# A change to a kernel

A Trainium2 kernel in raw Bass for eight cores. Each change is traced through the code before it is run; then its result is given, and at the end why.

## The inputs

From the reference program:

~~~python
kernel_name = 'mk_sandwich_d1_jaxref_1024_9f56c7'
def setup_inputs(seed: int = 0):
    np.random.seed(seed)
    _w = jnp.asarray
    def _L0_attn_setup():
        import jax, jax.numpy as jnp
        import numpy as np
        EPS = 1e-06
        def _phi(x):
            return jax.nn.elu(x) + 1.0
        key = jax.random.key(seed)
        k1, k2, k3, k4, k5 = jax.random.split(key, 5)
        B, S, H, Dh = (4, 4096, 16, 64)
        E = H * Dh
        query = jax.random.normal(k1, (B, S, E), dtype=jnp.float32)
        scale = 1.0 / np.sqrt(Dh)
        Wq = jax.random.normal(k2, (H, Dh, Dh), dtype=jnp.float32) * scale
        Wk = jax.random.normal(k3, (H, Dh, Dh), dtype=jnp.float32) * scale
        Wv = jax.random.normal(k4, (H, Dh, Dh), dtype=jnp.float32) * scale
        Wo = jax.random.normal(k5, (E, E), dtype=jnp.float32) * (1.0 / np.sqrt(E))
        return {'query': query, 'Wq': Wq, 'Wk': Wk, 'Wv': Wv, 'Wo': Wo}
    _L0_attn_in = _L0_attn_setup()
    def _L0_ffn_setup():
        import jax, jax.numpy as jnp
        import numpy as np
        D_MODEL = 1024
        key = jax.random.key(seed)
        k_x, k_w, k_a1, k_a2 = jax.random.split(key, 4)
        x = jax.random.normal(k_x, (4, 2048, D_MODEL), dtype=jnp.float32)
        weight = jax.random.normal(k_w, (D_MODEL, D_MODEL), dtype=jnp.float32) * 0.02
        aux_weight1 = jax.random.normal(k_a1, (D_MODEL, D_MODEL), dtype=jnp.float32) * 0.02
        aux_weight2 = jax.random.normal(k_a2, (D_MODEL, D_MODEL), dtype=jnp.float32) * 0.02
        bias = jnp.zeros((D_MODEL,), dtype=jnp.float32)
        return {'x': x, 'weight': weight, 'aux_weight1': aux_weight1, 'aux_weight2': aux_weight2, 'bias': bias}
    _L0_ffn_in = _L0_ffn_setup()
    _d = {
        "L0_attn_query": _L0_attn_in["query"],
        "L0_attn_Wq": _L0_attn_in["Wq"],
        "L0_attn_Wk": _L0_attn_in["Wk"],
        "L0_attn_Wv": _L0_attn_in["Wv"],
        "L0_attn_Wo": _L0_attn_in["Wo"],
        "L0_ffn_weight": _L0_ffn_in["weight"],
        "L0_ffn_aux_weight1": _L0_ffn_in["aux_weight1"],
        "L0_ffn_aux_weight2": _L0_ffn_in["aux_weight2"],
        "L0_ffn_bias": _L0_ffn_in["bias"],
    }
    _x0 = _d["L0_attn_query"]
    _d["L0_attn_query"] = jax.random.normal(jax.random.fold_in(jax.random.key(seed), 1), (16, 2048, 1024), dtype=_x0.dtype)
    del _x0
    return _d
~~~

## The kernel

This version passes the check below. Parts that the changes do not touch are left out, as marked.

~~~python
import numpy as np
import concourse.bass as bass
import concourse.mybir as mybir
from concourse.bass_utils import run_bass_kernel_spmd
from contextlib import ExitStack
F32 = mybir.dt.float32
BF16 = mybir.dt.bfloat16
AF = mybir.ActivationFunctionType
ALU = mybir.AluOpType
D = 1024
NCH = 8
NCORES = 8
SEQ_PER_CORE = 2
SEQLEN = 2048
NT = SEQLEN // 128
NG = SEQ_PER_CORE * NT
ROWS = SEQ_PER_CORE * SEQLEN
EPS_LN = 1e-5
EPS_ATTN = 1e-6
ALPHA = 0.125
B0 = 24
SLOTS = B0 + NG + 3
# ... lines 23 to 28 stand in the diff
    return T - 2 if B0 + 6 <= T < B0 + 10 else None
def q_at(T):
    s = T - B0
    if 11 <= T < 23:
# ... lines 33 to 36 left out
def den_at(T):
    s = T - B0
    if T == 17:
        return 0
    return s // 4 + 1 if s % 4 == 0 and 0 <= s <= 24 else None
def scale_at(T):
    s = T - B0
    if T in (21, 22):
        return 0, T - 21
    return (s // 4 + 1, s % 4 - 2) if 0 <= s < 28 and s % 4 >= 2 else None
def kv_at(T):
    s = T - B0
    if T < B0:
# ... lines 50 to 52 left out
def b_tile(T):
    return T - B0 if B0 <= T < B0 + NG else None
def b_tiles(T):
    s = T - B0
    if s == NG - 2:
        return [NG - 2, NG - 1]
    return [s] if 0 <= s < NG - 2 else []
def build_nc():
    nc = bass.Bass("TRN2", target_bir_lowering=False)
    x_d = nc.dram_tensor("x", [ROWS, D], F32, kind="ExternalInput").ap()
    wq_d = nc.dram_tensor("wq", [128, D], F32, kind="ExternalInput").ap()
    wk_d = nc.dram_tensor("wk", [128, D], F32, kind="ExternalInput").ap()
    wv_d = nc.dram_tensor("wv", [128, D], F32, kind="ExternalInput").ap()
    wo_d = nc.dram_tensor("wo", [D, D], F32, kind="ExternalInput").ap()
    wt_d = nc.dram_tensor("wt", [D, D], F32, kind="ExternalInput").ap()
    a1_d = nc.dram_tensor("a1", [D, D], F32, kind="ExternalInput").ap()
    a2_d = nc.dram_tensor("a2", [D, D], F32, kind="ExternalInput").ap()
    bias_d = nc.dram_tensor("bias", [1, D], F32, kind="ExternalInput").ap()
    eye_d = nc.dram_tensor("eye", [128, 128], F32, kind="ExternalInput").ap()
    y_d = nc.dram_tensor("y", [ROWS, D], F32, kind="ExternalOutput").ap()
    rden_d = nc.dram_tensor("rden_scratch", [NG // 4, 16, 512], BF16).ap()
    A = nc.alloc_sbuf_tensor
    wq_b = A("wq_b", [128, D], BF16)
    wk_b = A("wk_b", [128, D], BF16)
    wv_b = A("wv_b", [128, D], BF16)
    eye_f = A("eye_f", [128, 128], F32)
    eye_b = A("eye_b", [128, 128], BF16)
# ... lines 80 to 85 left out
    a2_b = big_aq[:, 0:NCH * D]
# ... lines 87 to 90 left out
    x1_b = [late[:, i * D:(i + 1) * D] for i in range(5)]
    t_b = [late[:, (5 + i) * D:(6 + i) * D] for i in range(2)]
    xn2_b = [big_aq[:, (14 + i) * D:(15 + i) * D] for i in range(2)]
    xn2t_b = [A(f"xn2t_b{i}", [128, D], BF16) for i in range(2)]
    xa_b = [first.bitcast(F32)[:, i * D:(i + 1) * D] for i in range(3)]
    xn_b = [first[:, (6 + i) * D:(7 + i) * D] for i in range(2)] + [A("xn_b2", [128, D], BF16)[:]]
    xb_b = [A(f"xb_b{i}", [128, D], F32) for i in range(3)]
# ... lines 98 to 101 left out
    rdbc_b = A("rdbc_b", [128, NCH * 512], BF16)
    junk_b = A("junk_b", [128, D], BF16)
    bias_b = xb_b[(NSTAGE + 1) % 3]
# ... lines 105 to 110 left out
    ones_b = A("ones_b", [128, 2], BF16)
    warm_s = A("warm_s", [128, 1], F32)
    pw_s = A("pw_s", [128, 1], F32)
    epsa_s = A("epsa_s", [128, 1], F32)
# ... lines 115 to 120 stand in the diff
    r1_s = [A(f"r1_s{i}", [128, 1], F32) for i in range(2)]
    ss_s = [A(f"ss_s{i}", [128, 4], F32) for i in range(2)]
    r2_s = [A(f"r2_s{i}", [128, 1], F32) for i in range(2)]
    r3_s = [A(f"r3_s{i}", [128, 1], F32) for i in range(2)]
    mb3_s = [A(f"mb3_s{i}", [128, 1], F32) for i in range(2)]
    r4_s = [A(f"r4_s{i}", [128, 1], F32) for i in range(2)]
    mb4_s = [A(f"mb4_s{i}", [128, 1], F32) for i in range(2)]
    PS_K = nc.alloc_psum_tensor("PS_K", [128, D], F32)
    PS_G = nc.alloc_psum_tensor("PS_G", [128, D], F32)
# ... lines 130 to 143 stand in the diff
    def rows(g):
        return slice(g * 128, (g + 1) * 128)
    with ExitStack() as st:
        def sem(name):
            return st.enter_context(nc.semaphore(name))
        s_xa = [sem(f"xa_loaded{i}") for i in range(3)]
# ... lines 150 to 157 stand in the diff
        g_const = sem("pool_const")
        g_s = sem("pool_small")
        g_xn = sem("pool_xn")
        g_w = sem("pool_weight_centred")
        g_r2 = sem("pool_r2")
# ... lines 163 to 181 stand in the diff
        a_rk = sem("act_relu_k")
        a_ex = sem("act_exp_k")
        a_rl = sem("act_relu_q")
        a_eq = sem("act_exp_q")
        a_gt = sem("act_gt")
        a_kvt = sem("act_kvt")
        a_kv = sem("act_kv_half")
        a_den = sem("act_den")
        a_s2 = sem("act_ss2")
        a_s3 = sem("act_ss3")
# ... lines 192 to 197 stand in the diff
        p_kvt = sem("pe_kvt")
        p_qp = sem("pe_q_piece")
        p_pp = sem("pe_p_piece")
        p_kv = sem("pe_kv_half")
        p_q = sem("pe_q")
        p_d = sem("pe_den")
        p_a = sem("pe_a")
        p_h = sem("pe_h")
        st.enter_context(nc.allow_low_precision(
            "deliberate bf16 matmul-operand casts; fp32 accumulation and elementwise math"))
        st.enter_context(nc.allow_non_contiguous_dma("broadcasts and small spreads"))
        block = st.enter_context(nc.Block())
        def xb_index(g):
            return NSTAGE + 2 + g
        def wait_xb(e, n):
            e.wait_ge(s_xb[n % 3], 16 * (n // 3 + 1))
# ... lines 214 to 216 left out
        def _(e):
            def load_first():
                e.dma_start(out=eye_f[:], in_=eye_d).then_inc(s_w["eye"], 16)
                e.dma_start(out=xb_b[0][:], in_=wk_d).then_inc(s_xb[0], 16)
            def stage(n):
                if n >= 3:
                    e.wait_ge(g_w, n - 2)
                elif n == 2:
                    e.wait_ge(v_w, 2)
                src, i = wt_d if n < NCH else wo_d, n + 1
                e.dma_start(out=xb_b[i % 3][:], in_=src[rows(n % NCH), :]).then_inc(s_xb[i % 3], 16)
            def load_bias():
                e.wait_ge(g_w, NSTAGE - 2)
                e.dma_start(out=bias_b[:], in_=bias_d.broadcast_to([128, D])
                            ).then_inc(s_xb[(NSTAGE + 1) % 3], 16)
            def load_b(g):
                n = xb_index(g)
                if g < 2:
                    e.wait_ge(g_w, NSTAGE - 1 + g)
                elif g == 2:
                    e.wait_ge(v_p, 2 * NCH)
# ... lines 238 to 257 stand in the diff
                    e.wait_ge(v_rd, b)
                e.dma_start(out=den_r[:], in_=den_s.rearrange("h (a b) -> h a b", b=64)
                            ).then_inc(s_den, 16)
            def keep(b):
# ... lines 262 to 270 stand in the diff
            for T in range(-1, SLOTS):
                s = T - B0
# ... lines 273 to 283 stand in the diff
                    load_bias()
                if T in (NSTAGE, NSTAGE + 1):
# ... lines 286 to 298 stand in the diff
        def _(e):
            n_small = [0]
            def small(inst):
                inst.then_inc(g_s, 1)
                n_small[0] += 1
            def settle():
                e.wait_ge(g_s, n_small[0])
            def load(name, dst, src):
                e.dma_start(out=dst, in_=src).then_inc(s_w[name], 16)
            def big(name, dst, src):
                load(name, dst.rearrange("p (c n) -> p c n", c=NCH),
                     src.rearrange("(c p) n -> p c n", p=128))
            def rstd(k, dst, var, scale):
                ve = ve_s[:, k:k + 1]
                small(e.tensor_scalar(ve, var, scale, float(EPS_LN), ALU.mult, ALU.add))
                settle()
                return e.tensor_tensor(dst, ve, pw_s[:], ALU.pow)
            def norm1(g):
                j = g % 2
                e.wait_ge(v_ag, g + 1)
                small(rstd(0, r1_s[j][:], ag_s[j][:, 1:2], 1.0))
                small(e.tensor_scalar(nm1_s[:, g:g + 1], ag_s[j][:, 0:1], -1.0, 0.0,
                                      ALU.mult, ALU.add))
                settle()
                wait_xa(e, g)
                if g >= 3:
                    e.wait_ge(p_g, g - 2)
                e.tensor_scalar(xn_b[g % 3], xa_b[g % 3], nm1_s[:, g:g + 1], r1_s[j][:],
# ... lines 327 to 334 stand in the diff
                e.tensor_scalar(chunk(dst, n % NCH, D), xb_b[(n + 1) % 3][:], nw_s[j][:], 1.0,
                                ALU.add, ALU.mult).then_inc(g_w, 1)
            def rstd4(g):
                j = g % 2
                e.wait_ge(a_s4, g + 1)
                if g >= 2:
                    e.wait_ge(v_y, g - 1)
                rstd(3, r4_s[j][:], ss_s[j][:, 3:4], 1.0 / D ** 3).then_inc(g_r4, 1)
            def shift4(g):
                j = g % 2
                e.wait_ge(g_r4, g + 1)
                small(e.tensor_scalar(mb4_s[j][:], ss_s[j][:, 2:3], r4_s[j][:], -1.0 / D,
                                      ALU.mult, ALU.mult))
                settle()
                e.wait_ge(a_s3, g + 1)
# ... lines 350 to 355 stand in the diff
                if g >= 2:
                    e.wait_ge(v_x1, g - 1)
                if g:
                    e.wait_ge(g_r2, g)
                rstd(1, r2_s[j][:], ss_s[j][:, 0:1], 1.0 / D).then_inc(g_r2, 1)
            def norm3(g):
                j = g % 2
                e.wait_ge(a_s3, g + 1)
                small(rstd(2, r3_s[j][:], ss_s[j][:, 1:2], 1.0 / D))
                settle()
                small(e.tensor_scalar(mb3_s[j][:], nm1_s[:, g:g + 1], r3_s[j][:], float(ALPHA),
# ... lines 367 to 381 stand in the diff
                s = T - B0
                if T < B0 and k_tile(T + 1) is not None:
# ... lines 384 to 394 stand in the diff
                for g in b_tiles(T)[:1]:
# ... lines 396 to 422 stand in the diff
                i.then_inc(p_k, 1)
                k_free[0] = (a_ex, g + 1)
            def gram(g):
                t = g % NT
                e.wait_ge(v_kf, g + 1)
                if g == NT:
                    e.wait_ge(v_gz, 1)
                for c in range(NCH):
                    for k in range(2):
                        hs = slice(c * 128 + 64 * k, c * 128 + 64 * (k + 1))
                        mm(PS_G[64 * k:64 * (k + 1), c * 64:(c + 1) * 64], kf_b[g % 2][:, hs],
                           xn_b[g % 3][:, hs], t == 0 and c == 0, t == NT - 1)
                for c in range(NCH):
                    i = mm(PS_G[:, 512 + c:513 + c], chunk(kf_b[g % 2], c), ones_b[:, 0:1],
                           t == 0 and c == 0, t == NT - 1)
                i.then_inc(p_g, 1)
# ... lines 439 to 445 stand in the diff
            def kv_t(seq):
                e.wait_ge(a_gt, seq + 1)
# ... lines 448 to 460 stand in the diff
                        e.wait_ge((a_kv, v_kv)[h], n)
                    mm(ps_kv[seq][:, h * 512:(h + 1) * 512], chunk(gt_b, c),
                       chunk(wo_b, c, D)[:, h * 512:(h + 1) * 512], True, True).then_inc(p_kv, 1)
            def q_half(i, h):
                if i == 0 and h == 0:
                    e.wait_ge(s_w["a1"], 16)
                    e.wait_ge(g_w, NCH)
                if i:
                    e.wait_ge(v_q, 2 * i - 1 + h)
                for k in range(NCH):
                    r = mm(PS_H[:, h * 512:(h + 1) * 512],
                           chunk(big_a1, k, D)[:, i * 128:(i + 1) * 128],
                           chunk(big_wt, k, D)[:, h * 512:(h + 1) * 512], k == 0, k == NCH - 1)
                r.then_inc(p_qp, 1)
            def p_half(i, h):
                if i == 0:
                    e.wait_ge(s_w["a2"], 16)
                    e.wait_ge(v_q, 2 * NCH)
                else:
                    e.wait_ge(v_p, 2 * i - 1 + h)
                for k in range(NCH):
                    r = mm(PS_H[:, h * 512:(h + 1) * 512],
                           chunk(q_b, k, D)[:, i * 128:(i + 1) * 128],
                           chunk(a2_b, k, D)[:, h * 512:(h + 1) * 512], k == 0, k == NCH - 1)
# ... lines 485 to 492 stand in the diff
                for c2 in range(2):
                    c = 2 * p + c2
                    r = mm(chunk(PS_K, c2, 512), chunk(wq_b, c),
                           xnt[:, c * SEQLEN + b * 512:c * SEQLEN + (b + 1) * 512], True, True)
                r.then_inc(p_q, 1)
                k_free[0] = (a_eq, i + 1)
            def den(b, s):
                e.wait_ge(v_qf, 4 * b + 4)
                e.wait_ge(v_gz, b // 4 + 1)
                if b == 0:
                    e.wait_ge(a_xt, NT)
                elif s < 3:
                    e.wait_ge(v_p, 2 * NCH)
                else:
                    e.wait_ge(a_t, s - 2)
                for c in range(NCH):
                    r = mm(ps_den(b), chunk(zblk_b, c, 16), chunk(qf_b[b % 3], c, 512),
                           c == 0, c == NCH - 1)
                r.then_inc(p_d, 1)
            def attend(g):
# ... lines 513 to 524 stand in the diff
                        r = mm(ps_att(g)[:, h * 512:(h + 1) * 512], qf_b[b % 3][:, lo:lo + 128],
# ... lines 526 to 534 stand in the diff
                        e.wait_ge(a_t, g - 1)
                    elif g == NG - 9:
# ... lines 537 to 558 stand in the diff
                if FIRST_Q <= T < FIRST_Q + NCH:
                    q_half(T - FIRST_Q, 0)
                if FIRST_P <= T < FIRST_P + NCH:
                    p_half(T - FIRST_P, 0)
                if T == 18 or s == 12:
# ... lines 564 to 581 stand in the diff
                    if k_tile(T) is not None:
                        k_feat(k_tile(T))
                    if last is not None:
                        gram(last)
                else:
                    if last is not None:
                        gram(last)
                    if k_tile(T) is not None:
                        k_feat(k_tile(T))
# ... lines 591 to 597 left out
        def _(e):
            def stats1(g):
                j = g % 2
                wait_xa(e, g)
                if g >= 2:
                    e.wait_ge(g_xn, g - 1)
                e.bn_stats(bn_s[j][:, 0:6], xa_b[g % 3][:, 0:512])
# ... lines 605 to 616 stand in the diff
                dst = chunk(qf_b[i // 4 % 3], i % 4, D)
                e.scalar_tensor_tensor(dst, exq_b[i % 2][:], 1.0, dst, ALU.min, ALU.add
                                       ).then_inc(v_qf, 1)
            def gram_out(seq):
                e.wait_ge(p_g, (seq + 1) * NT)
# ... lines 622 to 624 left out
                for k in range(2):
                    e.tensor_copy(
                        bass.AP(gblk_b, 64 * k * 1025, [[1024, 64], [128, NCH], [1, 64]]),
                        bass.AP(PS_G, 64 * k * 1024, [[1024, 64], [64, NCH], [1, 64]]))
                    i = e.tensor_copy(bass.AP(zblk_b, 64 * k * 128 + k, [[128, 64], [18, NCH]]),
                                      bass.AP(PS_G, 64 * k * 1024 + 512, [[1024, 64], [1, NCH]]))
                i.then_inc(v_gz, 1)
            def q_out(i, h):
                hs = slice(h * 512, (h + 1) * 512)
                e.wait_ge(p_qp, 2 * i + h + 1)
                e.tensor_copy(chunk(q_b, i, D)[:, hs], PS_H[:, hs]).then_inc(v_q, 1)
            def p_out(i, h):
                hs = slice(h * 512, (h + 1) * 512)
                e.wait_ge(p_pp, 2 * i + h + 1)
                if i == 0:
                    wait_xb(e, NSTAGE + 1)
                e.scalar_tensor_tensor(chunk(p_b, i, D)[:, hs], bias_b[:, hs], 1.0 / (ALPHA * D),
                                       PS_H[:, hs], ALU.mult, ALU.add).then_inc(v_p, 1)
            def kv_out(seq, c):
                e.wait_ge(p_kv, 2 * (seq * NCH + c) + 2)
                e.tensor_copy(chunk(kv_b[seq], c, D)[:, 512:1024], ps_kv[seq][:, 512:1024]
                              ).then_inc(v_kv, 1)
            def recip(b):
                e.wait_ge(s_den, 16 * (b + 1))
                if b:
                    e.wait_ge(s_rden, 16 * b)
                e.reciprocal(rden_r[:], den_r[:]).then_inc(v_rd, 1)
            def scale_q(b, half):
                e.wait_ge(s_rdbc, 32 * (b + 1))
                e.wait_ge(p_d, b + 1)
                for p in (2 * half, 2 * half + 1):
                    e.tensor_tensor(chunk(qf_b[b % 3], p, D), chunk(qf_b[b % 3], p, D),
                                    chunk(rdbc_b, p, D), ALU.mult).then_inc(v_q2, 1)
            def resid(g):
# ... lines 659 to 661 left out
                if g >= 5:
                    e.wait_ge(s_out[g % 5], 16 * (g // 5))
                e.scalar_tensor_tensor(x1_b[g % 5], ps_att(g)[:], r2_s[g % 2][:],
                                       xb_b[xb_index(g) % 3][:], ALU.mult, ALU.add
                                       ).then_inc(v_x1, 1)
            def finish(g):
                e.wait_ge(g_x1, g + 1)
# ... lines 669 to 674 stand in the diff
            e.wait_ge(s_w["eye"], 16)
            e.tensor_copy(eye_b[:], eye_f[:]).then_inc(v_w, 1)
            stats1(0)
            wait_xb(e, 0)
            e.tensor_copy(wk_b[:], xb_b[0][:]).then_inc(v_w, 1)
            e.wait_ge(v_const, 3)
            for T in range(SLOTS):
                s = T - B0
# ... lines 683 to 692 stand in the diff
                if FIRST_Q <= T < FIRST_Q + NCH:
                    q_out(T - FIRST_Q, 0)
                if FIRST_P <= T < FIRST_P + NCH:
# ... lines 696 to 705 stand in the diff
                    q_out(T - FIRST_Q, 1)
                if FIRST_P <= T < FIRST_P + NCH:
# ... lines 708 to 720 stand in the diff
                if len(q_at(T)) > 1:
                    qf(q_at(T)[1])
        @block.scalar
        def _(e):
            def load_a(g):
# ... lines 726 to 740 stand in the diff
                    e.wait_ge(*last_junk[0])
                return junk_b[:]
# ... lines 743 to 750 stand in the diff
                if n >= 2:
# ... lines 752 to 758 stand in the diff
                    e.wait_ge(p_g, g - 1)
                    e.wait_ge(v_kf, g - 1)
                e.activation(kf_b[g % 2][:], PS_K[:], AF.Relu).then_inc(a_rk, 1)
                e.activation(ex_b[g % 2][:], PS_K[:], AF.Exp).then_inc(a_ex, 1)
            def phi_q(i):
                b = i // 4
                e.wait_ge(p_q, i + 1)
                if b >= 3:
                    e.wait_ge(p_a, 4 * (b - 2))
                e.activation(chunk(qf_b[b % 3], i % 4, D), PS_K[:], AF.Relu).then_inc(a_rl, 1)
# ... lines 769 to 771 left out
            def gram_t_out(seq):
# ... lines 773 to 775 left out
                e.activation(gt_b[:], ps_gt[seq], AF.Copy).then_inc(a_gt, 1)
            def kv_t_out(seq):
                e.wait_ge(p_kvt, seq + 1)
                e.wait_ge(a_gt, seq + 1)
                e.activation(gt_b[:], ps_kv[seq][:], AF.Copy).then_inc(a_kvt, 1)
            def kv_out(seq, c):
                e.wait_ge(p_kv, 2 * (seq * NCH + c) + 1)
                if seq and c == 0:
                    e.wait_ge(p_g, NG)
                e.activation(chunk(kv_b[seq], c, D)[:, 0:512], ps_kv[seq][:, 0:512], AF.Copy
                             ).then_inc(a_kv, 1)
            def den_out(b):
# ... lines 788 to 790 left out
                e.activation(den_s[:], ps_den(b), AF.Identity, bias=epsa_s[0:16, :]
                             ).then_inc(a_den, 1)
            def tanh(g):
                j = g % 2
                e.wait_ge(p_h, g + 1)
                if g >= 2:
                    e.wait_ge(v_y, g - 1)
                e.activation(t_b[j], ps_ffn(g)[:], AF.Tanh, accum_out=ss_s[j][:, 2:3]).then_inc(a_t, 1)
            def square4(g):
                j = g % 2
                e.wait_ge(a_t, g + 1)
                if g >= 2:
                    e.wait_ge(g_r4, g - 1)
                e.activation(junk(), t_b[j], AF.Square, bias=ss_s[j][:, 2:3], scale=-float(D),
                             accum_out=ss_s[j][:, 3:4]).then_inc(a_s4, 1)
                last_junk[0] = (a_s4, g + 1)
            def square2(g):
# ... lines 808 to 811 left out
                e.activation(junk(), ps_att(g)[:], AF.Square, accum_out=ss_s[j][:, 0:1]
                             ).then_inc(a_s2, 1)
                last_junk[0] = (a_s2, g + 1)
            def square3(g):
                j = g % 2
                e.wait_ge(v_x1, g + 1)
                if g >= 2:
                    e.wait_ge(g_xn2, g - 1)
                e.activation(junk(), x1_b[g % 5], AF.Square, bias=nm1_s[:, g:g + 1],
                             accum_out=ss_s[j][:, 1:2]).then_inc(a_s3, 1)
                last_junk[0] = (a_s3, g + 1)
# ... lines 823 to 825 left out
            e.activation(warm_s[:], epsa_s[:], AF.Exp)
            for T in range(SLOTS):
                s = T - B0
# ... lines 829 to 838 stand in the diff
                if b_tile(T - 3) is not None and k_tile(T - 1) is None:
                    square4(s - 3)
                for g in b_tiles(T)[:1]:
                    square2(g)
                if b_tile(T - 3) is not None and k_tile(T - 1) is not None:
                    square4(s - 3)
                if den_at(T) is not None and T >= B0:
                    den_out(den_at(T))
                if T == 18 or s == 12:
                    kv_t_out(seq)
                if kvs[0] is not None:
# ... lines 850 to 856 stand in the diff
                for g in b_tiles(T)[:1]:
# ... lines 858 to 864 stand in the diff
                    phi_q(q_at(T)[1])
                if T == 17 or s == 11:
# ... lines 867 to 874 stand in the diff
    f32 = np.float32
    x = np.ascontiguousarray(np.asarray(L0_attn_query, dtype=f32))
    Wq = np.asarray(L0_attn_Wq, dtype=f32)
    Wk = np.asarray(L0_attn_Wk, dtype=f32)
    Wv = np.asarray(L0_attn_Wv, dtype=f32)
    wq = np.zeros((128, NCH, 128), dtype=f32)
    wk = np.zeros((128, NCH, 128), dtype=f32)
    wv = np.zeros((128, NCH, 128), dtype=f32)
    for c in range(NCH):
        for k in range(2):
            s = slice(64 * k, 64 * k + 64)
            wq[s, c, s] = Wq[2 * c + k]
            wk[s, c, s] = Wk[2 * c + k]
            wv[s, c, s] = Wv[2 * c + k]
    common = {
        "wq": wq.reshape(128, D),
        "wk": wk.reshape(128, D),
        "wv": wv.reshape(128, D),
# ... lines 893 to 895 left out
        "a2": np.ascontiguousarray(np.asarray(L0_ffn_aux_weight2, dtype=f32)),
# ... lines 897 to 914 left out
~~~

## The check

Each version is built for the chip and then run in the instruction-level simulator with its race detector on. The run must end, and the outputs must be finite and agree with the reference within bounds. A version can fail by a data race, a semaphore race, a deadlock, NaN or inf, wrong values, a read of memory that it has not written, or a refusal by the build. The simulator fills memory that was never written with NaN and refuses most reads of bytes that still belong to an earlier tile.

## Change 1, to the kernel above

~~~diff
--- before.py
+++ after.py
@@ -23,6 +23,7 @@
 FIRST_Q = 8
 FIRST_P = 16
 NSTAGE = 2 * NCH
+LOAD_LATE = 6
 def k_tile(T):
     if 0 <= T < B0 + 4:
         return T
@@ -115,6 +116,8 @@
     nm1_s = A("nm1_s", [128, NG], F32)
     bn_s = [A(f"bn_s{i}", [128, 12], F32) for i in range(2)]
     ag_s = [A(f"ag_s{i}", [128, 2], F32) for i in range(2)]
+    bnw_s = A("bnw_s", [128, 12], F32)
+    agw_s = [A(f"agw_s{i}", [128, 2], F32) for i in range(2)]
     sw_s = [A(f"sw_s{i}", [128, 1], F32) for i in range(2)]
     nw_s = [A(f"nw_s{i}", [128, 1], F32) for i in range(2)]
     ve_s = A("ve_s", [128, 4], F32)
@@ -130,14 +133,26 @@
     PS_A = nc.alloc_psum_tensor("PS_A", [128, D], F32)
     PS_H = nc.alloc_psum_tensor("PS_H", [128, D], F32)
     ps_t = [PS_A[:, i * 512:(i + 1) * 512].bitcast(BF16) for i in range(2)]
-    ps_gt = [ps_t[0], PS_G[:, 0:512].bitcast(BF16)]
+    ps_th = [PS_H[:, i * 512:(i + 1) * 512].bitcast(BF16) for i in range(2)]
+    ps_tg = PS_G[:, 0:512].bitcast(BF16)
+    ps_gt = [ps_t[0], ps_tg]
     ps_kv = [PS_A, PS_G]
     def ps_att(g):
         return PS_G if g > NT and g % 2 else PS_A
     def ps_ffn(g):
         return PS_K if g >= NG - 10 and g % 2 else PS_H
     def ps_den(b):
-        return (PS_A if b == 0 else PS_H)[0:16, 512:1024]
+        return PS_A[0:16, 512:1024] if b == 0 else PS_H[0:16, 0:512]
+    def ps_turn(g):
+        if g < NT:
+            return ps_t[g % 2]
+        if g < B0:
+            return ps_t[0]
+        return ps_th[1 if g in (B0, B0 + 6) else 0]
+    def ps_turn2(g):
+        if g < NT:
+            return ps_th[1]
+        return ps_tg if ps_att(g) is PS_G else ps_t[0]
     xnt3 = xnt.rearrange("p (c n) -> p c n", c=NCH)
     def chunk(buf, c, n=128):
         return buf[:, c * n:(c + 1) * n]
@@ -150,8 +165,7 @@
         s_xb = [sem(f"xb_loaded{i}") for i in range(3)]
         s_out = [sem(f"out_stored{i}") for i in range(5)]
         s_w = {n: sem(f"loaded_{n}") for n in ("eye", "wq", "wv", "a1", "a2")}
-        s_ta = [sem(f"xn_transposed{i}") for i in range(2)]
-        s_t2 = [sem(f"xn2_transposed{i}") for i in range(2)]
+        s_last = sem("last_half_stored")
         s_den = sem("den_spread")
         s_rden = sem("rden_stored")
         s_rdbc = sem("rden_broadcast")
@@ -163,19 +177,25 @@
         g_xn2 = sem("pool_xn2")
         g_r4 = sem("pool_r4")
         g_x1 = sem("pool_x1_shifted")
+        g_m4 = sem("pool_last_mean")
         v_const = sem("dve_const")
         v_w = sem("dve_eye_wk")
         v_bn = sem("dve_bn")
         v_ag = sem("dve_ag")
+        v_bw = sem("dve_weight_bn")
+        v_aw = sem("dve_weight_means")
         v_kf = sem("dve_kf")
         v_gz = sem("dve_gz")
         v_q = sem("dve_q_piece")
         v_p = sem("dve_p_piece")
         v_kv = sem("dve_kv_half")
+        v_t2 = sem("dve_xn2t")
         v_qf = sem("dve_qf")
         v_rd = sem("dve_rden")
         v_q2 = sem("dve_qf_scaled")
         v_x1 = sem("dve_x1")
+        v_c4 = sem("dve_last_centred")
+        v_yh = sem("dve_last_half")
         v_y = sem("dve_y")
         a_xt = sem("act_xnt")
         a_sw = sem("act_weight_sums")
@@ -192,6 +212,7 @@
         a_t = sem("act_tanh")
         a_s4 = sem("act_ss4")
         p_t1 = sem("pe_t1")
+        p_t2 = sem("pe_t2")
         p_k = sem("pe_k")
         p_g = sem("pe_g")
         p_gt = sem("pe_gt")
@@ -238,20 +259,6 @@
                 else:
                     e.wait_ge(v_x1, g - 2)
                 e.dma_start(out=xb_b[n % 3][:], in_=x_d[rows(g), :]).then_inc(s_xb[n % 3], 16)
-            def turn_a(g):
-                t = g % NT
-                e.wait_ge(g_xn, g + 1)
-                e.wait_ge(p_q, t // 4 * 4 + 4)
-                e.wait_ge(p_k, t + 1 if t < 2 else g - 1)
-                e.dma_start_transpose(out=xnt3[:, :, t * 128:(t + 1) * 128], in_=xn_b[g % 3]
-                                      ).then_inc(s_ta[g % 2], 16)
-            def turn2(g):
-                j = g % 2
-                e.wait_ge(g_xn2, g + 1)
-                if g >= 2:
-                    e.wait_ge(p_h, g - 1)
-                e.dma_start_transpose(out=xn2t_b[j].rearrange("p (c n) -> p c n", c=NCH),
-                                      in_=xn2_b[j]).then_inc(s_t2[j], 16)
             def spread(b):
                 e.wait_ge(a_den, b + 1)
                 if b:
@@ -262,9 +269,25 @@
                 e.wait_ge(v_rd, b + 1)
                 e.dma_start(out=rden_d[b].rearrange("h (a b) -> (h a) b", b=64), in_=rden_r[:]
                             ).then_inc(s_rden, 16)
+            def broadcast(b):
+                e.wait_ge(s_rden, 16 * (b + 1))
+                if b:
+                    e.wait_ge(v_q2, 4 * b)
+                src = rden_d[b].rearrange("(c two) n -> two c n", two=2)
+                for k in range(2):
+                    e.dma_start(
+                        out=rdbc_b[64 * k:64 * (k + 1), :].rearrange("p (c n) -> p c n", c=NCH),
+                        in_=src[k:k + 1].broadcast_to([64, NCH, 512])).then_inc(s_rdbc, 16)
             def store(g):
                 e.wait_ge(v_y, g + 1)
                 e.dma_start(out=y_d[rows(g), :], in_=x1_b[g % 5]).then_inc(s_out[g % 5], 16)
+            def store_last():
+                g = NG - 1
+                e.wait_ge(v_yh, 1)
+                e.dma_start(out=y_d[rows(g), 0:512], in_=x1_b[g % 5][:, 0:512]).then_inc(s_last, 16)
+                e.wait_ge(v_y, g + 1)
+                e.dma_start(out=y_d[rows(g), 512:1024], in_=x1_b[g % 5][:, 512:1024]
+                            ).then_inc(s_out[g % 5], 16)
             load_first()
             for n in range(3):
                 stage(n)
@@ -273,11 +296,6 @@
                 b = den_at(T - 1)
                 if b is not None:
                     keep(b)
-                for g in b_tiles(T - 1):
-                    turn2(g)
-                u = k_tile(T + 1)
-                if u is not None and u >= NT:
-                    turn_a(u)
                 if 3 <= T + 3 < NSTAGE:
                     stage(T + 3)
                 if T == NSTAGE - 2:
@@ -286,13 +304,18 @@
                     load_b(T - NSTAGE)
                 if T == B0 - 1:
                     load_b(2)
+                if b is not None:
+                    broadcast(b)
                 b = den_at(T)
                 if b is not None:
                     spread(b)
                 if s >= 0 and s + 3 < NG:
                     load_b(s + 3)
-                if b_tile(T - 3) is not None:
+                if s - 3 == NG - 1:
+                    store_last()
+                elif b_tile(T - 3) is not None:
                     store(s - 3)
+            e.wait_ge(s_last, 16)
             for i in range(5):
                 e.wait_ge(s_out[i], 16 * ((NG - i + 4) // 5))
         @block.gpsimd
@@ -327,8 +350,12 @@
                                 ALU.add, ALU.mult).then_inc(g_xn, 1)
             def centre(n):
                 j = n % 2
-                e.wait_ge(a_sw, n + 1)
-                small(e.tensor_scalar(nw_s[j][:], sw_s[j][:], -1.0 / D, 0.0, ALU.mult, ALU.add))
+                if n < NCH:
+                    e.wait_ge(v_aw, n + 1)
+                    small(e.tensor_scalar(nw_s[j][:], agw_s[j][:, 0:1], -1.0, 0.0, ALU.mult, ALU.add))
+                else:
+                    e.wait_ge(a_sw, n - NCH + 1)
+                    small(e.tensor_scalar(nw_s[j][:], sw_s[j][:], -1.0 / D, 0.0, ALU.mult, ALU.add))
                 settle()
                 wait_xb(e, n + 1)
                 dst = big_wt if n < NCH else wo_b
@@ -350,6 +377,11 @@
                 e.wait_ge(g_xn2, g + 1)
                 e.tensor_scalar(x1_b[g % 5], x1_b[g % 5], mb4_s[j][:], 1.0,
                                 ALU.add, ALU.mult).then_inc(g_x1, 1)
+            def mean4():
+                g = NG - 1
+                e.wait_ge(a_t, g + 1)
+                e.tensor_scalar(mb4_s[g % 2][:], ss_s[g % 2][:, 2:3], -1.0 / D, 0.0,
+                                ALU.mult, ALU.add).then_inc(g_m4, 1)
             def rstd2(g):
                 j = g % 2
                 e.wait_ge(a_s2, g + 1)
@@ -367,15 +399,12 @@
                                       ALU.mult, ALU.add))
                 settle()
                 if g >= 2:
-                    e.wait_ge(s_t2[j], 16 * (g // 2))
+                    e.wait_ge(p_t2, g - 1)
                 e.tensor_scalar(xn2_b[j], x1_b[g % 5], r3_s[j][:], mb3_s[j][:],
                                 ALU.mult, ALU.add).then_inc(g_xn2, 1)
             e.memset(pw_s[:], -0.5).then_inc(g_const, 1)
             e.memset(ones_b[:], 1.0).then_inc(g_const, 1)
             big("a1", big_a1, a1_d)
-            load("wq", wq_b[:], wq_d)
-            load("wv", wv_b[:], wv_d)
-            big("a2", a2_b, a2_d)
             e.wait_ge(g_const, 2)
             norm1(0)
             for T in range(SLOTS):
@@ -384,11 +413,19 @@
                     norm1(k_tile(T + 1))
                 if T < NSTAGE:
                     centre(T)
+                if T == LOAD_LATE:
+                    load("wq", wq_b[:], wq_d)
+                    big("a2", a2_b, a2_d)
+                    load("wv", wv_b[:], wv_d)
+                if s - 3 == NG - 1:
+                    mean4()
+                for g in b_tiles(T - 1)[1:]:
+                    norm3(g)
                 if b_tile(T - 3) is not None:
                     rstd4(s - 3)
                 for g in b_tiles(T)[:1]:
                     rstd2(g)
-                if b_tile(T - 3) is not None:
+                if b_tile(T - 3) is not None and s - 3 < NG - 1:
                     shift4(s - 3)
                 if T >= B0 and k_tile(T + 1) is not None:
                     norm1(k_tile(T + 1))
@@ -396,27 +433,54 @@
                     norm3(g)
                 for g in b_tiles(T)[1:]:
                     rstd2(g)
-                    norm3(g)
         @block.tensor
         def _(e):
             def mm(out, lhsT, rhs, start, stop):
                 return e.matmul(out, lhsT, rhs, start=start, stop=stop, skip_group_check=True)
             k_free = [None]
             def t1(g):
+                s = g - B0 if g < B0 + 4 else g + 2 - B0
                 e.wait_ge(g_xn, g + 1)
-                if g >= 2:
+                if g >= NT:
+                    e.wait_ge(a_xt, g)
+                elif g >= 2:
                     e.wait_ge(a_xt, g - 1)
+                if g == 18:
+                    e.wait_ge(a_gt, 1)
+                elif g == 19:
+                    e.wait_ge(a_kvt, 1)
+                elif 19 < g < B0:
+                    e.wait_ge(a_kv, 2 * (g - 19))
+                elif g >= B0:
+                    if s < 3:
+                        e.wait_ge(v_p, 2 * NCH)
+                    else:
+                        e.wait_ge(a_t, s - 2)
+                    if s == 1:
+                        e.wait_ge(a_den, 2)
+                    elif g == B0 + 6:
+                        e.wait_ge(v_t2, s - 1)
                 for c in range(NCH):
-                    i = e.transpose(chunk(ps_t[g % 2], c), chunk(xn_b[g % 3], c), eye_b[:])
+                    i = e.transpose(chunk(ps_turn(g), c), chunk(xn_b[g % 3], c), eye_b[:])
                 i.then_inc(p_t1, 1)
+            def t2(g):
+                e.wait_ge(g_xn2, g + 1)
+                if g in (0, 7):
+                    e.wait_ge(a_xt, B0 + g if g else B0 + 1)
+                if g < 2:
+                    e.wait_ge(v_p, 2 * NCH)
+                elif g < NT:
+                    e.wait_ge(a_t, g - 1)
+                for c in range(NCH):
+                    i = e.transpose(chunk(ps_turn2(g), c), chunk(xn2_b[g % 2], c), eye_b[:])
+                i.then_inc(p_t2, 1)
             def k_feat(g):
                 t = g % NT
-                if g < NT:
-                    e.wait_ge(a_xt, g + 1)
-                else:
-                    e.wait_ge(s_ta[g % 2], 16 * (t // 2 + 1))
+                e.wait_ge(a_xt, g + 1)
                 if g:
                     e.wait_ge(*k_free[0])
+                else:
+                    e.wait_ge(v_w, 2)
                 for c in range(NCH):
                     i = mm(chunk(PS_K, c), xnt[:, c * SEQLEN + t * 128:c * SEQLEN + (t + 1) * 128],
                            chunk(wk_b, c), True, True)
@@ -439,7 +503,7 @@
             def gram_t(seq):
                 e.wait_ge(v_gz, seq + 1)
                 if seq == 0:
-                    e.wait_ge(a_xt, NT)
+                    e.wait_ge(a_xt, NT + 2)
                 for c in range(NCH):
                     i = e.transpose(chunk(ps_gt[seq], c), chunk(gblk_b, c), eye_b[:])
                 i.then_inc(p_gt, 1)
@@ -448,13 +512,16 @@
                 if seq == 0:
                     e.wait_ge(s_w["wv"], 16)
                     e.wait_ge(a_den, 1)
+                    e.wait_ge(a_xt, NT + 3)
                 for c in range(NCH):
                     i = mm(chunk(ps_kv[seq], c), chunk(wv_b, c), chunk(gt_b, c), True, True)
                 i.then_inc(p_kvt, 1)
             def kv_piece(seq, c):
                 e.wait_ge(a_kvt, seq + 1)
-                if seq == 0 and c == 0:
-                    e.wait_ge(g_w, NSTAGE)
+                if seq == 0:
+                    e.wait_ge(a_xt, NT + 4 + c // 2)
+                    if c == 0:
+                        e.wait_ge(g_w, NSTAGE)
                 n = seq * NCH + c
                 for h in range(2):
                     if n:
@@ -485,8 +552,7 @@
                 r.then_inc(p_pp, 1)
             def q_step(i):
                 b, p = i % NT // 4, i % 4
-                if i < NT:
-                    e.wait_ge(a_xt, 4 * b + 4)
+                e.wait_ge(a_xt, i // 4 * 4 + 4)
                 if i == 0:
                     e.wait_ge(s_w["wq"], 16)
                 e.wait_ge(*k_free[0])
@@ -513,12 +579,15 @@
                 b, seq, t = g // 4, g // NT, g % NT
                 e.wait_ge(v_q2, 4 * b + 4)
                 if t == 0:
+                    e.wait_ge(a_xt, (B0, NG)[seq])
                     e.wait_ge(a_kv, NCH * (seq + 1))
                     e.wait_ge(v_kv, NCH * (seq + 1))
                 if g > NT + 1:
                     e.wait_ge(v_x1, g - 1)
                 elif g:
                     e.wait_ge(v_x1, g)
+                if g > NT + 1:
+                    e.wait_ge(v_t2, g - 1)
                 for h in range(2):
                     for c in range(NCH):
                         lo = c * 512 + t % 4 * 128
@@ -526,9 +595,13 @@
                                chunk(kv_b[seq], c, D)[:, h * 512:(h + 1) * 512],
                                c == 0, c == NCH - 1)
                 r.then_inc(p_a, 1)
-            def ffn_half(g, h, b):
+            def ffn_half(g, h, b, u):
                 if h == 0:
-                    e.wait_ge(s_t2[g % 2], 16 * (g // 2 + 1))
+                    e.wait_ge(v_t2, g + 1)
+                    if u is not None and u != B0 + 6:
+                        e.wait_ge(a_xt, u + 1)
+                    if b is not None:
+                        e.wait_ge(a_den, b + 1)
                     if g == 0:
                         e.wait_ge(v_p, 2 * NCH)
                     elif g > NG - 9:
@@ -537,22 +610,22 @@
                         e.wait_ge(a_eq, NG)
                     else:
                         e.wait_ge(a_t, g)
-                elif b is not None:
-                    e.wait_ge(a_den, b + 1)
+                elif g + 1 < NT:
+                    e.wait_ge(v_t2, g + 2)
                 ps = ps_ffn(g)
                 for c in range(NCH):
                     r = mm(ps[:, h * 512:(h + 1) * 512], chunk(xn2t_b[g % 2], c),
                            chunk(p_b, c, D)[:, h * 512:(h + 1) * 512], c == 0, c == NCH - 1)
                 if h:
                     r.then_inc(p_h, 1)
-            e.wait_ge(v_w, 2)
+            e.wait_ge(v_w, 1)
             for T in range(SLOTS):
                 s = T - B0
                 last, b, steps = k_tile(T - 1), den_at(T), q_at(T)
                 seq, kvs = kv_at(T)
-                if T < NT:
+                if T < B0:
                     t1(T)
-                for g in b_tiles(T):
+                for g in b_tiles(T)[:1]:
                     attend(g)
                 if b is not None and T >= B0:
                     den(b, s)
@@ -564,18 +637,26 @@
                     kv_t(seq)
                 if kvs[0] is not None:
                     kv_piece(seq, kvs[0])
+                if T >= B0 and k_tile(T) is not None:
+                    t1(k_tile(T))
                 if steps:
                     q_step(steps[0])
+                if b_tile(T - 1) is not None and s - 1 < NT:
+                    t2(s - 1)
                 if FIRST_Q <= T < FIRST_Q + NCH:
                     q_half(T - FIRST_Q, 1)
                 if FIRST_P <= T < FIRST_P + NCH:
                     p_half(T - FIRST_P, 1)
                 if b_tile(T - 2) is not None:
-                    ffn_half(s - 2, 0, b)
+                    ffn_half(s - 2, 0, b, k_tile(T))
                 if kvs[1] is not None:
                     kv_piece(seq, kvs[1])
+                if b_tile(T - 1) is not None and s - 1 >= NT:
+                    t2(s - 1)
                 if b_tile(T - 2) is not None:
-                    ffn_half(s - 2, 1, b)
+                    ffn_half(s - 2, 1, b, k_tile(T))
+                for g in b_tiles(T)[1:]:
+                    attend(g)
                 if kvs[2] is not None:
                     kv_piece(seq, kvs[2])
                 if T < B0:
@@ -605,12 +686,28 @@
                 e.bn_stats(bn_s[j][:, 6:12], xa_b[g % 3][:, 512:1024]).then_inc(v_bn, 1)
                 e.wait_ge(v_bn, g + 1)
                 e.bn_aggr(ag_s[j][:], bn_s[j][:]).then_inc(v_ag, 1)
+            def weight_means(n):
+                j = n % 2
+                wait_xb(e, n + 1)
+                if n:
+                    e.wait_ge(v_aw, n)
+                e.bn_stats(bnw_s[:, 0:6], xb_b[(n + 1) % 3][:, 0:512])
+                e.bn_stats(bnw_s[:, 6:12], xb_b[(n + 1) % 3][:, 512:1024]).then_inc(v_bw, 1)
+                e.wait_ge(v_bw, n + 1)
+                if n >= 2:
+                    e.wait_ge(g_w, n - 1)
+                e.bn_aggr(agw_s[j][:], bnw_s[:]).then_inc(v_aw, 1)
             def kf(g):
                 j = g % 2
                 e.wait_ge(a_ex, g + 1)
                 e.wait_ge(a_rk, g + 1)
                 e.scalar_tensor_tensor(kf_b[j][:], ex_b[j][:], 1.0, kf_b[j][:], ALU.min, ALU.add
                                        ).then_inc(v_kf, 1)
+            def xn2t(g):
+                e.wait_ge(p_t2, g + 1)
+                if g >= 2:
+                    e.wait_ge(p_h, g - 1)
+                e.tensor_copy(xn2t_b[g % 2][:], ps_turn2(g)).then_inc(v_t2, 1)
             def qf(i):
                 e.wait_ge(a_eq, i + 1)
                 e.wait_ge(a_rl, i + 1)
@@ -669,6 +766,21 @@
                 e.wait_ge(g_r4, g + 1)
                 e.scalar_tensor_tensor(x1_b[g % 5], t_b[g % 2], r4_s[g % 2][:], x1_b[g % 5],
                                        ALU.mult, ALU.add).then_inc(v_y, 1)
+            def finish_last():
+                g = NG - 1
+                spare = (g + 1) % 5
+                e.wait_ge(g_m4, 1)
+                e.wait_ge(s_out[spare], 16 * ((g - 4) // 5 + 1))
+                e.tensor_scalar(x1_b[spare], t_b[g % 2], mb4_s[g % 2][:], 1.0, ALU.add, ALU.mult
+                                ).then_inc(v_c4, 1)
+                e.wait_ge(v_c4, 1)
+                e.wait_ge(g_r4, g + 1)
+                e.wait_ge(g_xn2, g + 1)
+                for h in range(2):
+                    hs = slice(h * 512, (h + 1) * 512)
+                    i = e.scalar_tensor_tensor(x1_b[g % 5][:, hs], x1_b[spare][:, hs], r4_s[g % 2][:],
+                                               x1_b[g % 5][:, hs], ALU.mult, ALU.add)
+                    i.then_inc((v_yh, v_y)[h], 1)
             e.memset(gblk_b[:], 0.0).then_inc(v_const, 1)
             e.memset(zblk_b[:], 0.0).then_inc(v_const, 1)
             e.memset(epsa_s[:], float(EPS_ATTN)).then_inc(v_const, 1)
@@ -683,10 +795,10 @@
                 seq, kvs = kv_at(T)
                 if T == 17 or s == 11:
                     gram_out(seq)
+                if k_tile(T + 1) is not None:
+                    stats1(k_tile(T + 1))
                 if T >= B0 and k_tile(T - 1) is not None:
                     kf(k_tile(T - 1))
-                if k_tile(T + 1) is not None:
-                    stats1(k_tile(T + 1))
                 b = den_at(T - 1)
                 if b is not None:
                     recip(b)
@@ -696,10 +808,14 @@
                     p_out(T - FIRST_P, 0)
                 if T < B0 and k_tile(T - 1) is not None:
                     kf(k_tile(T - 1))
+                if T < NCH:
+                    weight_means(T)
                 if kvs[0] is not None:
                     kv_out(seq, kvs[0])
                 if scale_at(T) is not None and scale_at(T)[1]:
                     scale_q(*scale_at(T))
+                if b_tile(T - 1) is not None and s - 1 < NT:
+                    xn2t(s - 1)
                 for g in b_tiles(T)[:1]:
                     resid(g)
                 if FIRST_Q <= T < FIRST_Q + NCH:
@@ -708,13 +824,17 @@
                     p_out(T - FIRST_P, 1)
                 if q_at(T):
                     qf(q_at(T)[0])
+                if b_tile(T - 1) is not None and s - 1 >= NT:
+                    xn2t(s - 1)
                 if kvs[1] is not None:
                     kv_out(seq, kvs[1])
                 if scale_at(T) is not None and not scale_at(T)[1]:
                     scale_q(*scale_at(T))
                 if kvs[2] is not None:
                     kv_out(seq, kvs[2])
-                if b_tile(T - 3) is not None:
+                if s - 3 == NG - 1:
+                    finish_last()
+                if b_tile(T - 3) is not None and s - 3 < NG - 1:
                     finish(s - 3)
                 for g in b_tiles(T)[1:]:
                     resid(g)
@@ -726,15 +846,6 @@
                 if g >= 3:
                     e.wait_ge(g_xn, g - 2)
                 e.dma_start(out=xa_b[g % 3], in_=x_d[rows(g), :]).then_inc(s_xa[g % 3], 16)
-            def broadcast(b):
-                e.wait_ge(s_rden, 16 * (b + 1))
-                if b:
-                    e.wait_ge(v_q2, 4 * b)
-                src = rden_d[b].rearrange("(c two) n -> two c n", two=2)
-                for k in range(2):
-                    e.dma_start(
-                        out=rdbc_b[64 * k:64 * (k + 1), :].rearrange("p (c n) -> p c n", c=NCH),
-                        in_=src[k:k + 1].broadcast_to([64, NCH, 512])).then_inc(s_rdbc, 16)
             last_junk = [None]
             def junk():
                 if last_junk[0]:
@@ -743,8 +854,11 @@
             def cache(g):
                 t = g % NT
                 e.wait_ge(p_t1, g + 1)
+                if g >= NT:
+                    e.wait_ge(p_q, t // 4 * 4 + 4)
+                    e.wait_ge(p_k, t + 1)
                 e.activation(xnt3[:, :, t * 128:(t + 1) * 128],
-                             ps_t[g % 2].rearrange("p (c n) -> p c n", c=NCH),
+                             ps_turn(g).rearrange("p (c n) -> p c n", c=NCH),
                              AF.Copy).then_inc(a_xt, 1)
             def weight_sums(n):
                 wait_xb(e, n + 1)
@@ -752,7 +866,7 @@
                     e.wait_ge(g_w, n - 1)
                 e.activation(junk(), xb_b[(n + 1) % 3][:], AF.Identity,
                              accum_out=sw_s[n % 2][:]).then_inc(a_sw, 1)
-                last_junk[0] = (a_sw, n + 1)
+                last_junk[0] = (a_sw, n - NCH + 1)
             def phi_k(g):
                 e.wait_ge(p_k, g + 1)
                 if g >= 2:
@@ -829,10 +943,12 @@
                 seq, kvs = kv_at(T)
                 if b_tile(T - 3) is not None:
                     tanh(s - 3)
+                for g in b_tiles(T - 1)[1:]:
+                    square3(g)
                 if k_tile(T - 1) is not None:
                     phi_k(k_tile(T - 1))
-                if T < NT:
-                    cache(T)
+                if k_tile(T) is not None:
+                    cache(k_tile(T))
                 u = k_tile(T)
                 if u is not None and u + 3 < NG:
                     load_a(u + 3)
@@ -850,7 +966,7 @@
                     kv_out(seq, kvs[0])
                 if q_at(T):
                     phi_q(q_at(T)[0])
-                if T < NSTAGE:
+                if NCH <= T < NSTAGE:
                     weight_sums(T)
                 if kvs[1] is not None:
                     kv_out(seq, kvs[1])
@@ -858,7 +974,6 @@
                     square3(g)
                 for g in b_tiles(T)[1:]:
                     square2(g)
-                    square3(g)
                 if kvs[2] is not None:
                     kv_out(seq, kvs[2])
                 if len(q_at(T)) > 1:
@@ -867,8 +982,6 @@
                     gram_t_out(seq)
                 if T == 17:
                     den_out(0)
-                if den_at(T - 1) is not None:
-                    broadcast(den_at(T - 1))
     return nc
 def kernel(L0_attn_query, L0_attn_Wq, L0_attn_Wk, L0_attn_Wv, L0_attn_Wo,
            L0_ffn_weight, L0_ffn_aux_weight1, L0_ffn_aux_weight2, L0_ffn_bias):
~~~

### Trace

1. Hunks in diff order.
 - `LOAD_LATE`; new `bnw_s`, `agw_s`.
 - PSUM views `ps_th` (PS_H), `ps_tg` (PS_G bank 0), `ps_turn`, `ps_turn2`; `ps_den(b>0)` moves from PS_H bank 1 to bank 0.
 - Semaphores: `s_ta`, `s_t2` go (4). `s_last`, `g_m4`, `v_bw`, `v_aw`, `v_t2`, `v_c4`, `v_yh`, `p_t2` come (8).
 - Sync: `turn_a`, `turn2` removed; `broadcast` arrives from ScalarE; `store_last`.
 - Pool: `centre` reads DVE means for n<8; `mean4`; `norm3` waits `p_t2`; late loads; `norm3(31)` moves one slot later.
 - PE: `t1` for all 32 tiles, `t2`, new `a_xt` waits, `attend(31)` moved to slot end.
 - DVE: `weight_means`, `xn2t`, `finish_last`, `stats1` moved.
 - ScalarE: `cache` for all tiles, `weight_sums` only n=8..15, `square3(31)` moved.

2. Space and operands. About 64 raw bytes per partition are added, so no sum is needed. `tensor_scalar` with a [128,1] pointer plus 1.0 is a form already used. VectorE and ScalarE may read bf16 from PSUM, and the transposes write bf16, matching their inputs. GpSimd touches no PSUM.

3. Weight means. `stage(n)` fills xb buffer (n+1)%3; `weight_means(n)` has `wait_xb(e, n + 1)`. Could `bnw_s` be rewritten under `bn_aggr`? `e.wait_ge(v_aw, n)` closes that. `agw_s[j]` and `nw_s[j]` at n=2: `e.wait_ge(g_w, 1)` means centre(0) finished. Reload: `stage(3)` waits `g_w` 1, and centre(0) needed `v_aw` 1, so both readers are finished. At n=8 `weight_sums` bumps `a_sw` to 1 and `centre` waits 8-8+1=1. `last_junk` has the same offset. Sign: -mean against -sum/D agree.

4. Late loads. At T=6 `wq`, `a2`, `wv` are issued. Consumers wait on `s_w` in `q_step(0)`, `p_half(0)`, `kv_t(0)`, at T=11 or later. Nothing else could use `a2_b` earlier, since the previous version filled it unguarded at the start.

5. PS_A bank 0, T=16..23. t1(16) waits `a_xt` 16, t1(17) waits 17, so earlier transposes are read. `gram_t(0)` waits `a_xt` 18 (cache(17)); t1(18) waits `a_gt` 1; `kv_t` waits `a_xt` 19 and `a_den` 1; t1(19) waits `a_kvt` 1. Piece c waits `a_xt` 20+c//2, and t1(20) waits `a_kv` 2, t1(23) waits 8. These fit two pieces per slot from T=19; the `kv_at` body for T<B0 is left out. `attend(0)` waits `a_xt` 24. den(0) sits in bank 1 behind `a_xt` 16.

6. PS_H, s=0..4.
 - s=0: den(1) in bank 0, t1(24) in bank 1, both after `v_p` 16.
 - s=1: t1(25) in bank 0 needs `a_den` 2; t2(0) in bank 1 needs `a_xt` 25, so cache(24) has read it.
 - s=2: t1(26) in bank 0 needs `a_xt` 26. t2(1) in bank 1: is xn2t(0) finished? It waits `g_xn2` 2, which follows `a_s3` 2 and `v_x1` 2 from resid(1). In DVE slot 1 xn2t(0) stands before resid(1), and VectorE is strict FIFO, so `v_x1` 2 from resid(1) covers xn2t(0); ordered.
 - s=3: t1(27) waits `a_t` 1, and tanh(0) opens ScalarE's slot 3.
 - s=4: den(2) waits `a_t` 2; ffn(2) h=0 waits `a_den` 3.

7. s=6..9, tiles 28..31 (`k_tile` gives T-2). t1(28) in bank 0 waits `a_t` 4. s=8: den(3) takes bank 0, so t1(30) goes to bank 1 behind `v_t2` 7 and `a_t` 6; t2(7) waits `a_xt` 31 = cache(30). ffn(6) h=0 skips `a_xt` for u=30, but bank 0 holds only den(3), guarded by `a_den` 4; h=1 waits `v_t2` 8, which follows t2(7). No bank is shared unordered here.

8. Middle t2. t2(g), 2≤g<16, waits `a_t` g-1, so tanh(g-2) has read bank 1. xn2t(g-1) is covered because `ffn_half(g-2, 1)` already waited `v_t2` g on the same queue. ffn(15) h=1 has no new wait, but h=0 waited `v_t2` 16 and t2(16) is in PS_A. `xn2t(g)` waits `p_h` g-1 before reusing `xn2t_b`.

9. Tiles from 16. t2(g) overwrites bank 0 of `ps_att(g)`: square2 feeds rstd2 and resid, and `g_xn2` follows `a_s3` and `v_x1`. The next writer `attend(g+2)` waits `v_t2` g+1. attend(17) writes PS_G, drained before attend(16) by `a_kv`/`v_kv` 16. Bf16 transposes clear written bits, but no open accumulation shares those banks.

10. `xnt` overwrite. cache(16) waits `p_q` 4 and `p_k` 1; cache(28) waits `p_q` 16 and `p_k` 13. Can cache(28) hang ScalarE, which also issues phi_q? The removed `turn_a(28)` needed the same `p_q` 16, and k_feat(28) on PE depended on it, so q_step(15) is issued before k_feat(28). A hang on `p_q` 16 would need q_step(15) to depend on ScalarE work issued behind cache(28). The q schedule is partly left out; nothing printed shows that dependence, since `k_free` before q_step(15) names earlier ScalarE work.

11. Broadcast on Sync. At T=18 keep(0) waits `v_rd` 1, broadcast waits `s_rden` 16; DVE's recip depends only on the previous slot's `spread`. scale_q(0) comes at T=21. For s=0, recip and broadcast are at s=1, scaling at s=2 and 3. The `v_q2` wait for `rdbc_b` reuse moved with it. Removed transposes carried `p_k`, `p_q`, `p_h` waits; `cache` and `xn2t` now have them, and `norm3` has `p_t2` g-1 for `xn2_b`.

12. Tail. At s=30 attend(31) needs `v_x1` 30 and `v_t2` 30; t2(29) precedes it in PE's slot, and xn2t(29) precedes resid(31) on DVE. square3(31) and norm3(31) run at s=31, t2(30) at s=31, t2(31) at s=32, ffn(31) at s=33, finish_last at s=34 = T 58, the last slot.

13. `mean4` and `finish_last`. Does `mean4` overwrite `mb4_s[1]` under shift4(29)? It waits `a_t` 32; tanh(31) waits `v_y` 30, and finish(29) needed `g_x1` 30. Closed. Spare is (32)%5=2: stores 2,7,12,17,22,27 are six, and the wait is 16*(27//5+1)=96. `v_c4` orders the read back; `g_r4` 32 and `g_xn2` 32 protect `x1_b[1]`. `v_y` reaches 32; `s_out[1]` gets 7 stores and is waited 16*7; `s_last` 16. Algebra: (t-mean)*r4+x1 matches the old form.

14. Weighing: no fault found. The riskiest new access is t1(30)/t2(7) sharing PS_H bank 1, closed by `e.wait_ge(v_t2, s - 1)` and the `a_xt` 31 wait. Residual doubt is the unseen q and kv schedules behind steps 5 and 10, which could only hang. The forecast is a pass.

Verdict before the run: it passes the check (chance of passing: 83 in 100).

### Result

The version passed the check. It also gave the right result on a Trainium2 chip.

## Why change 1 passed

A near version deadlocked:

~~~text
DeadlockException: Deadlock detected!
simulate(): machine quiescent with 5 timeline(s) still parked — deadlock:
  Core 0: ACT waits for PE, PE waits for ACT.
  Core 0: ACT is stuck at I-6587 (EventSemaphore, just before kernel.py:860): pe_t1 (Sem162) is 30 and must be >= 31. PE I-3654 (Matmult, kernel.py:464) would add 1, but comes 8 instructions after I-3646, where PE is stuck; 1 more instruction would add to it.
  Core 0: PE is stuck at I-3646 (EventSemaphore, just before kernel.py:464): act_den (Sem157) is 3 and must be >= 4. ACT I-6601 (Activation, kernel.py:905) would add 1, but comes 14 instructions after I-6587, where ACT is stuck; 4 more instructions would add to it.
[cut]
~~~

From that version to this one:

~~~diff
--- before.py
+++ after.py
@@ -149,5 +149,5 @@
         if g < B0:
             return ps_t[0]
-        return ps_th[1 if g == B0 else 0]
+        return ps_th[1 if g in (B0, B0 + 6) else 0]
     def ps_turn2(g):
         if g < NT:
@@ -459,6 +459,6 @@
                     if s == 1:
                         e.wait_ge(a_den, 2)
-                    elif s and s % 4 == 0:
-                        e.wait_ge(a_den, s // 4 + 2)
+                    elif g == B0 + 6:
+                        e.wait_ge(v_t2, s - 1)
                 for c in range(NCH):
                     i = e.transpose(chunk(ps_turn(g), c), chunk(xn_b[g % 3], c), eye_b[:])
@@ -466,6 +466,6 @@
             def t2(g):
                 e.wait_ge(g_xn2, g + 1)
-                if g == 0:
-                    e.wait_ge(a_xt, B0 + 1)
+                if g in (0, 7):
+                    e.wait_ge(a_xt, B0 + g if g else B0 + 1)
                 if g < 2:
                     e.wait_ge(v_p, 2 * NCH)
@@ -599,5 +599,5 @@
                 if h == 0:
                     e.wait_ge(v_t2, g + 1)
-                    if u is not None:
+                    if u is not None and u != B0 + 6:
                         e.wait_ge(a_xt, u + 1)
                     if b is not None:
~~~

The near version broke in slot s=8, where tile 30 is transposed (`k_tile` gives T-2) and `den(3)` is issued just before `t1(30)` on PE. `den(3)` uses PS_H bank 0. `ps_turn` therefore sends tile 30 to bank 1 through `1 if g in (B0, B0 + 6) else 0`, so `t1(30)` need not wait for `den_out(3)`.

The near version kept tile 30 in bank 0 and made `t1(30)` wait for `a_den` 8//4+2 = 4. ScalarE reaches `cache(30)`, which waits `p_t1` 31, before `den_out(3)`, the activation that would raise `a_den` from 3. The message shows exactly this: ACT needs pe_t1 31, PE needs act_den 4, each increment standing behind the other's wait. The rule, that an in-order queue cannot pass a wait, comes from the code's issue order and the message.

Moving banks needs new orderings, and they are acyclic. `t1(30)` waits `v_t2` 7, so xn2t(6) has read bank 1, and `a_t` 6, from a tanh ahead of `cache(30)` on ScalarE. `t2(7)` waits `a_xt` 31 before rewriting bank 1. `ffn_half(6, 0)` guards bank 0 with `a_den` 4 and `a_t` 6 and needs no `a_xt` 31; its second half waits `v_t2` 8.

The trace in hindsight. The forecast was right. Step 7 decided it: it found the bank change for tile 30 and the waits `v_t2` 7, `a_t` 6, `a_xt` 31 and `a_den` 4. It tested those only for unordered sharing; it did not ask whether `t1(30)` and `cache(30)` can form a cycle with `den_out(3)`, which is where the near version stopped. Step 10 asked about a hang for `cache(28)` only. Steps 4, 5 and 10 rested partly on left-out lines or on the earlier version; the simulator pass settles for that run the hang doubt named in step 14, and the separate chip result was right too.

To carry over. When a transpose shares a PSUM bank with another matmul result on in-order queues, check its wait both ways: that it orders the bank's readers, and that the awaited increment is not issued behind a wait for the transpose itself.
